# A change to a kernel

A Trainium2 kernel in Tile for eight cores. Each change is traced through the code before it is run; then its result is given, and at the end why.

## The kernel

This version passes the check below. Lines that stand in the diff are not repeated here, as marked.

~~~python
import numpy as np
import ml_dtypes
from concourse import mybir
BF = mybir.dt.bfloat16
F32 = mybir.dt.float32
I32 = mybir.dt.int32
AF = mybir.ActivationFunctionType
OP = mybir.AluOpType
AX = mybir.AxisListType
CORES = ("core_a", "core_b", "hbm")
GROUPS = [list(range(8))]
EPS = 1e-5
RSQRT_MAGIC = 0x5F3759DF
def input_shard_spec():
    return {
        "x": (CORES, None, None),
        "ctx_1024": (CORES, None, None),
        "L0_ffn_W1": (CORES, None),
        "L0_ffn_W2": (None, CORES),
    }
def _tables():
    inv = 1.0 / 10000.0 ** (np.arange(0, 16, 2, dtype=np.float32) / 16)
    ang = np.outer(np.arange(512, dtype=np.float32), inv)
    cos, sin = np.cos(ang).T, np.sin(ang).T
    c16, s16 = np.repeat(cos, 2, axis=0), np.repeat(sin, 2, axis=0)
    s16 = s16 * np.where(np.arange(16) % 2 == 0, -1.0, 1.0)[:, None]
# ... lines 27 to 47 stand in the diff
    def __init__(self, tc, ins, outs, pools):
# ... lines 49 to 55 stand in the diff
    def mm(self, key, out, lhsT, rhs, start, stop, **kw):
        r = self.nc.tensor.matmul(out, lhsT, rhs, start=start, stop=stop, skip_group_check=True, **kw)
        self._chain(key, r)
        return r
    def tr(self, key, out, in_, ident):
        r = self.nc.tensor.transpose(out, in_, ident)
        self._chain(key, r)
        return r
    def _chain(self, key, r):
        prev = self.last_mm.get(id(key))
        if prev is not None:
            self.tc.add_manual_dep(
                r.ins, prev.ins.name,
# ... lines 69 to 117 stand in the diff
        rope, small, low = _tables()
        t_rope = nc.inline_tensor(rope, name="rope_tab")
        t_small = nc.inline_tensor(small, name="small_tab")
        t_low = nc.inline_tensor(low, name="low_tab")
        A = "L0_attn_"
        X = "L0_xattn_"
        F = "L0_ffn_"
        def ld(eng, shape, src, name, dt=BF, sl=None):
# ... lines 126 to 227 stand in the diff
        self.tr(pt, pt[:], self.vec[:], self.ident[0:8, 0:8])
        self.gb = w.tile([128, 8], F32, name="gb")
        nc.vector.tensor_copy(self.gb[:], pt[:])
    def affine_T(self, out, ps, which):
        nc = self.nc
        for c in range(2):
            g = self.gb[:, 4 * which + c:4 * which + c + 1]
            b = self.gb[:, 4 * which + 2 + c:4 * which + 3 + c]
# ... lines 236 to 281 stand in the diff
        nc.vector.tensor_reduce(part[:, 0:1], self.ws1[:], axis=AX.X, op=OP.add, apply_absolute_value=True)
        nc.vector.tensor_reduce(part[:, 1:2], self.ws2[:].rearrange("p c f -> p (c f)"), axis=AX.X, op=OP.add,
# ... lines 284 to 289 stand in the diff
        self.mm(pt, pt[:], self.onesf[:], tot[:], True, True)
        thr = w.tile([128, 4], F32, name="thr")
        nc.vector.tensor_scalar(thr[:, 0:2], pt[:], 0.5 / 262144.0, 0.5e-8, op0=OP.mult, op1=OP.max)
        nc.vector.tensor_scalar(thr[:, 2:4], thr[:, 0:2], -1.0, None, op0=OP.mult)
        tern = w.tile([128, 512], BF, name="tern")
        neg = w.tile([128, 512], BF, name="neg")
        for k, s in ((0, self.ws1[:]), (1, self.ws2[:].rearrange("p c f -> p (c f)"))):
# ... lines 297 to 302 stand in the diff
            self.tr(pw, pw[:, s], tern[:, s], self.ident)
        mine = w.tile([128, 512], BF, name="mineW")
# ... lines 305 to 459 stand in the diff
            tc.psum_pool(name="ps", bufs=1) as ps:
        k = K(tc, ins, outs, (w, sb, ps))
# ... lines 462 to 484 stand in the diff
~~~

## The check

Each version is built for the chip and then run in the instruction-level simulator with its race detector on. The run must end, and the outputs must be finite and agree with the reference within bounds. A version can fail by a data race, a semaphore race, a deadlock, NaN or inf, wrong values, a read of memory that it has not written, or a refusal by the build. The simulator fills memory that was never written with NaN and refuses most reads of bytes that still belong to an earlier tile. Tile gives a tile its slot at its first write; tiles of one tag take their slots in the order in which the code first writes them, while other ready work may be reordered; a deadlock over slots is found when the kernel is built.

## Change 1, to the kernel above

~~~diff
--- before.py
+++ after.py
@@ -27,21 +27,23 @@
     tq = np.tile(np.concatenate([c16, s16]), (4, 1))
     tc_ = np.tile(c16, (8, 1))
     ts_ = np.tile(s16, (8, 1))
-    rope = np.stack([tq, tc_, ts_], axis=1).reshape(128, 1536)
+    rope = np.stack([tq, tc_, ts_], axis=1).reshape(128, 3, 2, 256).transpose(0, 2, 1, 3).reshape(128, 1536)
     p = np.arange(128)
     ident = np.eye(128)
-    sel = (p[:, None] // 64 == np.arange(2)[None]).astype(np.float64)
     blk = (p[:, None] // 64 == p[None] // 64).astype(np.float64)
-    small = np.concatenate([ident, blk, sel, np.ones((128, 2))], axis=1)
+    sel = np.zeros((128, 8, 16))
+    for c in range(8):
+        sel[p, c, 2 * c + p // 64] = 1.0
+    small = np.concatenate([ident, blk, sel.reshape(128, 128)], axis=1)
     exp_ = np.zeros((16, 8, 128))
     for c in range(8):
         for q in range(128):
             exp_[2 * c + q // 64, c, q] = 1.0
-    row = np.zeros((16, 4, 512))
-    for b in range(4):
-        for i in range(2):
-            row[2 * b + i, b, i * 256:(i + 1) * 256] = 1.0
-    low = np.concatenate([exp_.reshape(16, 1024), row.reshape(16, 2048)], axis=1)
+    row = np.zeros((16, 2, 512))
+    for b in range(2):
+        for i in range(4):
+            row[4 * b + i, b, i * 128:(i + 1) * 128] = 1.0
+    low = np.concatenate([exp_.reshape(16, 1024), row.reshape(16, 1024)], axis=1)
     bf = ml_dtypes.bfloat16
     return rope.astype(bf), small.astype(bf), low.astype(bf)
 class K:
@@ -49,7 +51,9 @@
         self.tc, self.nc, self.ins, self.out = tc, tc.nc, ins, outs[0]
         self.w, self.sb, self.ps = pools
         self.last_mm = {}
+        self.kept = []
         self.uid = 0
+        self.step = 0
     def name(self, s):
         self.uid += 1
         return f"{s}_{self.uid}"
@@ -69,49 +73,54 @@
                 mybir.DependencyInfo(mybir.DependencyClass.NoSync, mybir.DependencyReason.DATA),
                 reason="psum group order")
         self.last_mm[id(key)] = r
-    def bank(self, shape, dt=F32):
-        t = self.ps.tile(shape, dt, name=self.name("bk"), tag="mm", bufs=4)
-        self._keep(t)
+    def bank(self, shape, dt=F32, tag="mm", bufs=3):
+        t = self.ps.tile(shape, dt, name=self.name("bk"), tag=tag, bufs=bufs)
+        self.kept.append(t)
         return t
+    def warm(self, key, out, n):
+        for _ in range(n):
+            self.mm(key, out, self.filler[:, 0:128], self.filler[:, 0:out.shape[-1]], True, True)
     def wide(self, shape, dt=F32):
-        t = self.ps.tile(shape, dt, name=self.name("wd"), tag="sc", bufs=2)
-        self._keep(t)
-        return t
-    def _keep(self, t):
-        if not hasattr(self, "kept"):
-            self.kept = []
-        self.kept.append(t)
+        return self.bank(shape, dt, "sc", 2)
     def tmp(self, shape, dt, tag, bufs=2):
         return self.sb.tile(shape, dt, name=self.name(tag), tag=tag, bufs=bufs)
-    def rsqrt(self, out, v, n, p, tag):
-        nc = self.nc
-        h = self.tmp([p, n], I32, "rs_h" + tag)
+    def rsqrt_many(self, out, v, n, p, tag):
+        nc = self.nc
         y = self.tmp([p, n], F32, "rs_y" + tag)
         a = self.tmp([p, n], F32, "rs_a" + tag)
         b = self.tmp([p, n], F32, "rs_b" + tag)
-        nc.vector.tensor_scalar(h[:], v.bitcast(I32), 1, None, op0=OP.logical_shift_right)
-        nc.vector.tensor_scalar(y[:].bitcast(I32), h[:], -1.0, float(RSQRT_MAGIC), op0=OP.mult, op1=OP.add)
+        nc.vector.tensor_scalar(y[:].bitcast(I32), v.bitcast(I32), -0.5, float(RSQRT_MAGIC), op0=OP.mult, op1=OP.add)
         nc.vector.tensor_tensor(a[:], y[:], y[:], op=OP.mult)
         nc.vector.tensor_tensor(a[:], a[:], v, op=OP.mult)
         nc.vector.tensor_scalar(b[:], a[:], 0.375, -1.25, op0=OP.mult, op1=OP.add)
         nc.vector.tensor_tensor(b[:], b[:], a[:], op=OP.mult)
         nc.vector.scalar_tensor_tensor(out, b[:], 1.875, y[:], op0=OP.add, op1=OP.mult)
-    def stats(self, src, n, p, tag):
-        nc = self.nc
-        st = self.tmp([p, n, 6], F32, "st" + tag)
-        mv = self.tmp([p, n, 2], F32, "mv" + tag)
-        for i in range(n):
-            nc.vector.bn_stats(st[:, i, :], src[:, i, :])
-            nc.vector.bn_aggr(mv[:, i, :], st[:, i, :])
-        return mv
-    def inv_std(self, mv, n, p, tag):
-        v = self.tmp([p, n], F32, "ve" + tag)
-        r = self.tmp([p, n], F32, "ri" + tag)
-        self.nc.vector.tensor_scalar(v[:], mv[:, :, 1], 1.0, EPS, op0=OP.mult, op1=OP.add)
-        self.rsqrt(r[:], v[:], n, p, tag)
-        return r
-    def center(self, eng, out, src, mv, r, i, ri):
-        eng.tensor_scalar(out, src, mv[:, i, 0:1], r[:, ri:ri + 1], op0=OP.subtract, op1=OP.mult)
+    def rsqrt_one(self, out, v, p, tag):
+        nc = self.nc
+        s = self.tmp([p, 4], F32, "rs1" + tag, 4)
+        y, a, b = s[:, 0:1], s[:, 1:2], s[:, 2:3]
+        nc.vector.tensor_scalar(y.bitcast(I32), v.bitcast(I32), -0.5, float(RSQRT_MAGIC), op0=OP.mult, op1=OP.add)
+        nc.vector.tensor_scalar(a, y, v, y, op0=OP.mult, op1=OP.mult)
+        nc.vector.tensor_scalar(b, a, 0.375, -1.25, op0=OP.mult, op1=OP.add)
+        nc.vector.tensor_scalar(b, b, a, 1.875, op0=OP.mult, op1=OP.add)
+        nc.vector.tensor_scalar(out, b, y, None, op0=OP.mult)
+    def norm(self, src, p, tag, twice=False):
+        nc = self.nc
+        st = self.tmp([p, 6], F32, "st" + tag)
+        mv = self.tmp([p, 2], F32, "mv" + tag, 3)
+        v = self.tmp([p, 2], F32, "ve" + tag)
+        r = self.tmp([p, 2], F32, "ri" + tag, 3)
+        nc.vector.bn_stats(st[:], src)
+        nc.vector.bn_aggr(mv[:], st[:])
+        nc.vector.tensor_scalar(v[:, 0:1], mv[:, 1:2], 1.0, EPS, op0=OP.mult, op1=OP.add)
+        if not twice:
+            self.rsqrt_one(r[:, 0:1], v[:, 0:1], p, tag)
+            return mv[:, 0:1], r[:, 0:1]
+        nc.vector.tensor_scalar(v[:, 1:2], mv[:, 1:2], 1.0 + EPS, EPS * EPS, op0=OP.mult, op1=OP.add)
+        self.rsqrt_many(r[:], v[:], 2, p, tag)
+        return mv[:, 0:1], r[:, 0:1], r[:, 1:2]
+    def center(self, eng, out, src, mean, r):
+        eng.tensor_scalar(out, src, mean, r, op0=OP.subtract, op1=OP.mult)
     def load(self):
         nc, w = self.nc, self.w
         ins = {n: v[tuple(slice(None) for _ in v.shape)] for n, v in self.ins.items()}
@@ -126,102 +135,119 @@
             t = w.tile(shape, dt, name=name)
             eng.dma_start(out=t[:] if sl is None else t[sl], in_=src)
             return t
-        sy, ac, gp = nc.sync, nc.scalar, nc.gpsimd
-        self.xt = ld(sy, [128, 4, 256], ins["x"][0].rearrange("(t p) f -> p t f", p=128), "xt")
-        self.small = ld(ac, [128, 260], t_small[:, :], "small")
+        sy, ac = nc.sync, nc.scalar
+        self.xt = w.tile([128, 4, 256], BF, name="xt")
+        xv = ins["x"][0].rearrange("(t p) f -> p t f", p=128)
+        sy.dma_start(out=self.xt[:, 0:2, :], in_=xv[:, 0:2, :])
+        self.small = ld(ac, [128, 384], t_small[:, :], "small")
+        self.wb = w.tile([96, 256], BF, name="wb")
+        ac.dma_start(out=self.wb[0:64, :], in_=ins[A + "Wqb"])
+        ac.dma_start(out=self.wb[64:96, 0:128], in_=ins[A + "Wkvb"])
         self.wa = w.tile([128, 2, 96], BF, name="wa")
         sy.dma_start(out=self.wa[:, :, 0:64], in_=ins[A + "Wqa"].rearrange("(c p) f -> p c f", p=128))
         sy.dma_start(out=self.wa[:, :, 64:96], in_=ins[A + "Wkva"].rearrange("(c p) f -> p c f", p=128))
-        self.wb = w.tile([96, 256], BF, name="wb")
-        ac.dma_start(out=self.wb[0:64, :], in_=ins[A + "Wqb"])
-        ac.dma_start(out=self.wb[64:96, 0:128], in_=ins[A + "Wkvb"])
-        self.rope = ld(sy, [128, 3, 512], t_rope[:, :].rearrange("p (k t) -> p k t", k=3), "rope")
+        self.rope = w.tile([128, 2, 3, 256], BF, name="rope")
+        rv = t_rope[:, :].rearrange("p (h k t) -> p h k t", h=2, k=3)
+        sy.dma_start(out=self.rope[:, 0], in_=rv[:, 0])
+        sy.dma_start(out=self.xt[:, 2:4, :], in_=xv[:, 2:4, :])
         self.ctx = ld(sy, [64, 1, 256], ins["ctx_1024"].rearrange("o p f -> p o f"), "ctx")
+        sy.dma_start(out=self.rope[:, 1], in_=rv[:, 1])
         self.vec = w.tile([8, 128], BF, name="vec")
         for i, n in enumerate(("ln1_g", "ln1_b", "ln2_g", "ln2_b")):
-            gp.dma_start(out=self.vec[2 * i:2 * i + 2, :], in_=ins[X + n].rearrange("(c p) -> c p", p=128))
-        self.wk = ld(sy, [128, 2, 1024], ins[X + "wk"].rearrange("(c p) f -> p c f", p=128), "wk")
-        self.wv = ld(sy, [128, 2, 1024], ins[X + "wv"].rearrange("(c p) f -> p c f", p=128), "wv")
+            sy.dma_start(out=self.vec[2 * i:2 * i + 2, :], in_=ins[X + n].rearrange("(c p) -> c p", p=128))
         self.ws1 = ld(sy, [128, 256], ins[F + "W1"], "ws1")
         self.ws2 = ld(sy, [128, 2, 128], ins[F + "W2"].rearrange("(c p) f -> p c f", p=128), "ws2")
-        self.wo = ld(sy, [128, 8, 256], ins[X + "wo"].rearrange("(c p) f -> p c f", p=128), "wo")
+        self.wk = ld(sy, [128, 2, 1024], ins[X + "wk"].rearrange("(c p) f -> p c f", p=128), "wk")
         self.wout = ld(sy, [128, 2, 256], ins[A + "Wout"].rearrange("(c p) f -> p c f", p=128), "wout")
-        self.low = ld(gp, [16, 3072], t_low[:, :], "low")
         self.brow = w.tile([1, 4, 256], BF, name="brow")
         for i, n in enumerate((A + "bout", X + "bo", X + "b2", F + "b2")):
-            gp.dma_start(out=self.brow[0:1, i, :], in_=ins[n].rearrange("(o f) -> o f", o=1))
-        self.b1 = ld(gp, [8, 128], ins[X + "b1"].rearrange("(c p) -> c p", p=128), "b1")
-        self.fb1 = ld(gp, [8, 128], ins[F + "b1"].rearrange("(c p) -> c p", p=128), "fb1")
+            sy.dma_start(out=self.brow[0:1, i, :], in_=ins[n].rearrange("(o f) -> o f", o=1))
+        self.wv = ld(sy, [128, 2, 1024], ins[X + "wv"].rearrange("(c p) f -> p c f", p=128), "wv")
         self.wq = ld(sy, [128, 2, 1024], ins[X + "wq"].rearrange("(c p) f -> p c f", p=128), "wq")
+        self.wo = ld(sy, [128, 8, 256], ins[X + "wo"].rearrange("(c p) f -> p c f", p=128), "wo")
+        self.low = ld(sy, [16, 2048], t_low[:, :], "low")
+        self.b1 = ld(sy, [8, 128], ins[X + "b1"].rearrange("(c p) -> c p", p=128), "b1")
+        self.fb1 = ld(sy, [8, 128], ins[F + "b1"].rearrange("(c p) -> c p", p=128), "fb1")
         self.w1 = ld(sy, [128, 2, 1024], ins[X + "w1"].rearrange("(c p) f -> p c f", p=128), "w1")
         self.w2 = ld(sy, [128, 8, 256], ins[X + "w2"].rearrange("(c p) f -> p c f", p=128), "w2")
         self.ident = self.small[:, 0:128]
         self.blk = self.small[:, 128:256]
-        self.sel = self.small[:, 256:258]
+        self.sel = self.small[:, 256:384].rearrange("p (c h) -> p c h", c=8)
         self.ones = w.tile([128, 128], BF, name="ones")
         nc.gpsimd.memset(self.ones[:], 1.0)
         self.onesf = w.tile([128, 128], F32, name="onesf")
         nc.gpsimd.memset(self.onesf[:], 1.0)
-    def front(self):
+    def front_weights(self):
         nc, w = self.nc, self.w
-        wqx = w.tile([64, 4, 4, 2, 16], BF, name="wqx")
+        self.wqx = w.tile([64, 4, 4, 2, 16], BF, name="wqx")
         src = self.wb[0:64, :].rearrange("p (v g d) -> p g v d", v=4, g=4)
         src2 = self.wb[0:64, :].rearrange("p (v g d e) -> p g v d e", v=4, g=4, e=2)
-        for g in range(4):
-            nc.gpsimd.tensor_copy(wqx[:, g, :, 0, :], src[:, g])
-            dst = wqx[:, g, :, 1, :].rearrange("p v (d e) -> p v d e", e=2)
-            nc.gpsimd.tensor_copy(dst[:, :, :, 0], src2[:, g, :, :, 1])
-            nc.gpsimd.tensor_copy(dst[:, :, :, 1], src2[:, g, :, :, 0])
-        wkx = w.tile([96, 2, 4, 2, 16], BF, name="wkx")
+        dst = self.wqx[:].rearrange("p g v s (d e) -> p s e g v d", e=2)
         kv = self.wb[64:96, 0:128].rearrange("p (v d two) -> p v d two", v=4, two=2)
-        kv2 = self.wb[64:96, 0:128].rearrange("p (v d e two) -> p v d e two", v=4, e=2, two=2)
+        kv2 = self.wb[64:96, 0:128].rearrange("p (v d e two) -> p two e v d", v=4, e=2, two=2)
+        self.wkx = w.tile([96, 2, 4, 2, 16], BF, name="wkx")
+        kd = self.wkx[64:96].rearrange("p k v s (d e) -> p k e v s d", e=2)
+        nc.gpsimd.tensor_copy(self.wkx[64:96, 0], kv[:, :, :, 0].unsqueeze(2).to_broadcast([32, 4, 2, 16]))
         for e in range(2):
-            nc.gpsimd.tensor_copy(wkx[64:96, 0, :, e, :], kv[:, :, :, 0])
-            d = wkx[64:96, 1, :, e, :].rearrange("p v (d e) -> p v d e", e=2)
-            nc.gpsimd.tensor_copy(d[:, :, :, 0], kv2[:, :, :, 1, 0])
-            nc.gpsimd.tensor_copy(d[:, :, :, 1], kv2[:, :, :, 0, 0])
-        wvx = w.tile([96, 64], BF, name="wvx")
-        nc.gpsimd.tensor_copy(wvx[64:96, :].rearrange("p (v d) -> p v d", v=4), kv[:, :, :, 1])
-        mv = self.stats(self.xt, 4, 128, "a")
-        r = self.inv_std(mv, 4, 128, "a")
-        xn = self.tmp([128, 4, 256], BF, "xn", 1)
-        for t in range(4):
-            self.center(nc.vector, xn[:, t, :], self.xt[:, t, :], mv, r, t, t)
-        xT = w.tile([128, 2, 512], BF, name="xT")
-        pt = self.bank([128, 2, 512], BF)
-        for t in range(4):
+            nc.gpsimd.tensor_copy(kd[:, 1, e], kv2[:, 0, 1 - e].unsqueeze(2).to_broadcast([32, 4, 2, 8]))
+        nc.scalar.copy(self.wqx[:, :, :, 0, :], src)
+        for e in range(2):
+            nc.scalar.copy(dst[:, 1, e], src2[:, :, :, :, 1 - e])
+        self.wvx = w.tile([96, 64], BF, name="wvx")
+        nc.gpsimd.tensor_copy(self.wvx[64:96, :].rearrange("p (v d) -> p v d", v=4), kv[:, :, :, 1])
+        self.kT = [w.tile([128, 256], BF, name=f"kT{h}") for h in range(2)]
+        self.qT = [w.tile([128, 4, 256], BF, name=f"qT{h}") for h in range(2)]
+        self.V = [w.tile([128, 2, 4, 17], BF, name=f"V{h}") for h in range(2)]
+        for h in range(2):
+            nc.gpsimd.memset(self.V[h][:], 1.0)
+    def front(self, h):
+        nc = self.nc
+        xn = self.tmp([128, 2, 256], BF, "xn")
+        st = self.tmp([128, 2, 6], F32, "sta")
+        mv = self.tmp([128, 2, 2], F32, "mva")
+        v = self.tmp([128, 2], F32, "vea")
+        r = self.tmp([128, 2], F32, "ria")
+        for i in range(2):
+            nc.vector.bn_stats(st[:, i], self.xt[:, 2 * h + i, :])
+        for i in range(2):
+            nc.vector.bn_aggr(mv[:, i], st[:, i])
+        nc.vector.tensor_scalar(v[:], mv[:, :, 1], 1.0, EPS, op0=OP.mult, op1=OP.add)
+        self.rsqrt_many(r[:], v[:], 2, 128, "a")
+        for i in range(2):
+            self.center(nc.vector, xn[:, i, :], self.xt[:, 2 * h + i, :], mv[:, i, 0:1], r[:, i:i + 1])
+        yield
+        pt = self.bank([128, 2, 256], BF)
+        for i in range(2):
             for c in range(2):
-                self.tr(pt, pt[:, c, t * 128:(t + 1) * 128], xn[:, t, c * 128:(c + 1) * 128], self.ident)
-        for c in range(2):
-            nc.scalar.copy(xT[:, c, :], pt[:, c, :])
-        pa = self.bank([96, 512])
+                self.tr(pt, pt[:, c, i * 128:(i + 1) * 128], xn[:, i, c * 128:(c + 1) * 128], self.ident)
+        xT = self.tmp([128, 2, 256], BF, "xT")
+        nc.scalar.copy(xT[:], pt[:])
+        yield
+        pa = self.bank([96, 256])
         for c in range(2):
             self.mm(pa, pa[:], self.wa[:, c, :], xT[:, c, :], c == 0, c == 1)
-        aT = w.tile([96, 512], BF, name="aT")
+        aT = self.tmp([96, 256], BF, "aT")
         nc.scalar.copy(aT[:], pa[:])
-        self.kT = w.tile([128, 512], BF, name="kT")
-        kp = self.bank([128, 512])
-        ks = self.bank([128, 512])
-        for e, dst in ((0, kp), (1, ks)):
-            self.mm(dst, dst[:], wkx[64:96, e].rearrange("p v e d -> p (v e d)"), aT[64:96, :], True, True,
+        yield
+        pk = self.bank([128, 2, 256])
+        for e in range(2):
+            self.mm(pk, pk[:, e, :], self.wkx[64:96, e].rearrange("p v e d -> p (v e d)"), aT[64:96, :], True, True,
                     tile_position=(64, 0))
-        k0 = self.tmp([128, 512], F32, "k0", 1)
-        k1 = self.tmp([128, 512], F32, "k1", 1)
-        nc.vector.tensor_tensor(k0[:], kp[:], self.rope[:, 1, :], op=OP.mult)
-        nc.vector.tensor_tensor(k1[:], ks[:], self.rope[:, 2, :], op=OP.mult)
-        nc.vector.tensor_tensor(self.kT[:], k0[:], k1[:], op=OP.add)
-        self.qT = w.tile([128, 4, 512], BF, name="qT")
-        for g in range(4):
-            pq = self.bank([128, 512])
-            self.mm(pq, pq[:], wqx[:, g].rearrange("p v e d -> p (v e d)"), aT[0:64, :], True, True)
-            nc.vector.tensor_tensor(self.qT[:, g, :], pq[:], self.rope[:, 0, :], op=OP.mult)
-        self.V = w.tile([128, 4, 4, 17], BF, name="V")
-        nc.gpsimd.memset(self.V[:], 1.0)
-        pv = self.bank([128, 4, 64])
-        for t in range(4):
-            self.mm(pv, pv[:, t, :], aT[64:96, t * 128:(t + 1) * 128], wvx[64:96, :], t == 0, True,
+        k0 = self.tmp([128, 2, 256], F32, "k0")
+        nc.vector.tensor_tensor(k0[:], pk[:], self.rope[:, h, 1:3, :], op=OP.mult)
+        nc.vector.tensor_tensor(self.kT[h][:], k0[:, 0, :], k0[:, 1, :], op=OP.add)
+        for gg in range(2):
+            pq = self.bank([128, 2, 256])
+            for i in range(2):
+                self.mm(pq, pq[:, i, :], self.wqx[:, 2 * gg + i].rearrange("p v e d -> p (v e d)"), aT[0:64, :],
+                        True, True)
+            nc.vector.tensor_tensor(self.qT[h][:, 2 * gg:2 * gg + 2, :], pq[:],
+                                    self.rope[:, h, 0:1, :].to_broadcast([128, 2, 256]), op=OP.mult)
+        pv = self.bank([128, 2, 64])
+        for i in range(2):
+            self.mm(pv, pv[:, i, :], aT[64:96, i * 128:(i + 1) * 128], self.wvx[64:96, :], i == 0, True,
                     tile_position=(64, 0))
-        nc.scalar.copy(self.V[:, :, :, 0:16], pv[:].rearrange("p t (v d) -> p t v d", v=4))
+        nc.scalar.copy(self.V[h][:, :, :, 0:16], pv[:].rearrange("p t (v d) -> p t v d", v=4))
     def vectors(self):
         nc, w = self.nc, self.w
         pt = self.bank([128, 8], BF)
@@ -236,46 +262,57 @@
             nc.vector.tensor_scalar(out[:, c, :], ps[:, c, :], g, b, op0=OP.mult, op1=OP.add)
     def context(self):
         nc, w = self.nc, self.w
-        mv = self.stats(self.ctx, 1, 64, "c")
-        r = self.inv_std(mv, 1, 64, "c")
+        m, r = self.norm(self.ctx[:, 0, :], 64, "c")
         cn = self.tmp([64, 256], BF, "cn", 1)
-        self.center(nc.vector, cn[:], self.ctx[:, 0, :], mv, r, 0, 0)
+        self.center(nc.vector, cn[:], self.ctx[:, 0, :], m, r)
+        yield
         pt = self.bank([128, 2, 64], BF)
         for c in range(2):
             self.tr(pt, pt[:, c, :], cn[:, c * 128:(c + 1) * 128], self.ident[0:64, 0:64])
         cT = self.tmp([128, 2, 64], BF, "cT", 1)
         self.affine_T(cT, pt, 0)
-        pk = self.wide([64, 2, 512])
-        pv = self.wide([64, 2, 512])
-        for dst, wt in ((pk, self.wk), (pv, self.wv)):
-            for h in range(2):
-                for c in range(2):
-                    self.mm(dst, dst[:, h, :], cT[:, c, :], wt[:, c, h * 512:(h + 1) * 512], c == 0, c == 1)
-        sq = self.tmp([64, 1024], F32, "ksq", 1)
-        nc.scalar.activation(sq[:], pk[:].rearrange("p a b -> p (a b)"), AF.Square)
+        yield
+        kb = self.tmp([64, 16, 64], BF, "kb", 1)
+        vb = self.tmp([64, 1024], BF, "vb", 1)
+        sq = self.tmp([64, 16, 64], F32, "ksq", 1)
         ss = self.tmp([64, 16], F32, "kss", 1)
-        nc.vector.tensor_reduce(ss[:], sq[:].rearrange("p (h d) -> p h d", h=16), axis=AX.X, op=OP.add)
+        for h in range(2):
+            pk = self.bank([64, 512])
+            for c in range(2):
+                self.mm(pk, pk[:], cT[:, c, :], self.wk[:, c, h * 512:(h + 1) * 512], c == 0, c == 1)
+            hs = slice(8 * h, 8 * h + 8)
+            nc.vector.tensor_copy(kb[:, hs, :].rearrange("p h d -> p (h d)"), pk[:])
+            nc.gpsimd.tensor_tensor(sq[:, hs, :], kb[:, hs, :], kb[:, hs, :], op=OP.mult)
+            nc.vector.tensor_reduce(ss[:, hs], sq[:, hs, :], axis=AX.X, op=OP.add)
+            pv = self.bank([64, 512])
+            for c in range(2):
+                self.mm(pv, pv[:], cT[:, c, :], self.wv[:, c, h * 512:(h + 1) * 512], c == 0, c == 1)
+            nc.vector.tensor_copy(vb[:, h * 512:(h + 1) * 512], pv[:])
+            if h == 0:
+                yield
         nc.vector.tensor_scalar(ss[:], ss[:], 1e-24, None, op0=OP.max)
         rk = self.tmp([64, 16], F32, "krk", 1)
-        self.rsqrt(rk[:], ss[:], 16, 64, "k")
+        self.rsqrt_many(rk[:], ss[:], 16, 64, "k")
         kn = self.tmp([64, 1024], BF, "kn", 1)
-        nc.vector.tensor_tensor(kn[:].rearrange("p (h d) -> p h d", h=16),
-                                pk[:].rearrange("p a (h d) -> p (a h) d", h=8),
+        nc.vector.tensor_tensor(kn[:].rearrange("p (h d) -> p h d", h=16), kb[:],
                                 rk[:].unsqueeze(2).to_broadcast([64, 16, 64]), op=OP.mult)
-        vb = self.tmp([64, 1024], BF, "vb", 1)
-        nc.scalar.copy(vb[:], pv[:].rearrange("p a b -> p (a b)"))
-        pm = self.wide([128, 8, 128])
-        for c in range(8):
-            s = slice(c * 128, (c + 1) * 128)
-            self.mm(pm, pm[:, c, :], vb[:, s], kn[:, s], True, True)
+        yield
         mt = self.tmp([128, 8, 128], BF, "mt", 1)
-        nc.vector.tensor_tensor(mt[:], pm[:], self.blk.unsqueeze(1).to_broadcast([128, 8, 128]), op=OP.mult)
+        for h in range(2):
+            pm = self.bank([128, 4, 128])
+            for i in range(4):
+                s = slice((4 * h + i) * 128, (4 * h + i + 1) * 128)
+                self.mm(pm, pm[:, i, :], vb[:, s], kn[:, s], True, True)
+            nc.vector.tensor_tensor(mt[:, 4 * h:4 * h + 4, :], pm[:], self.blk.unsqueeze(1).to_broadcast([128, 4, 128]),
+                                    op=OP.mult)
+            yield
         self.G = w.tile([128, 8, 256], BF, name="G")
         for b in range(4):
             pg = self.bank([128, 2, 256])
             for i in range(2):
                 self.mm(pg, pg[:, i, :], mt[:, 2 * b + i, :], self.wo[:, 2 * b + i, :], True, True)
             nc.vector.tensor_copy(self.G[:, 2 * b:2 * b + 2, :], pg[:])
+            yield
     def ternary(self, cc):
         nc, w = self.nc, self.w
         part = w.tile([128, 2], F32, name="part")
@@ -284,6 +321,7 @@
                                 apply_absolute_value=True)
         inc = cc.remote_dma_broadcast_einops(self.parts[:], part[:], remote_sem=cc.sems[0], repeat="R p f -> S p R f")
         cc.wait_inc(cc.sems[0], inc, acquire=[self.parts[:]])
+        yield
         tot = w.tile([128, 2], F32, name="tot")
         nc.vector.tensor_reduce(tot[:], self.parts[:].rearrange("p r k -> p k r"), axis=AX.X, op=OP.add)
         pt = self.bank([128, 2])
@@ -297,6 +335,7 @@
             sl = slice(k * 256, (k + 1) * 256)
             nc.vector.tensor_scalar(neg[:, sl], s, thr[:, 2 + k:3 + k], None, op0=OP.is_lt)
             nc.vector.scalar_tensor_tensor(tern[:, sl], s, thr[:, k:k + 1], neg[:, sl], op0=OP.is_gt, op1=OP.subtract)
+        yield
         pw = self.bank([128, 512], BF)
         for c in range(4):
             s = slice(c * 128, (c + 1) * 128)
@@ -305,155 +344,164 @@
         nc.vector.tensor_copy(mine[:], pw[:])
         inc = cc.remote_dma_broadcast_einops(self.wt[:], mine[:], remote_sem=cc.sems[1], repeat="R p f -> S p R f")
         cc.wait_inc(cc.sems[1], inc, acquire=[self.wt[:]])
-    def attention(self, tiles, on):
-        nc = self.nc
-        for ti, t in enumerate(tiles):
-            po = self.bank([128, 16, 17])
-            blocks = [(g, j) for g in range(4) for j in range(t + 1)]
-            first = True
-            for p in range(2):
-                for ch in range(t + 1):
-                    sc = self.wide([128, 2, 512])
-                    for b in range(4):
-                        g, j = blocks[4 * ch + b]
-                        for kk in range(2):
-                            kv = 2 * p + kk
-                            rows = slice(32 * kv, 32 * kv + 32)
-                            self.mm(sc, sc[:, kk, b * 128:(b + 1) * 128], self.kT[rows, j * 128:(j + 1) * 128],
-                                    self.qT[rows, g, t * 128:(t + 1) * 128], b == 0, True,
-                                    tile_position=(32 * kv, 0))
-                    pT = self.tmp([128, 2, 4, 128], BF, "pT", 4)
-                    nc.scalar.activation(pT[:], sc[:].rearrange("p k (b q) -> p k b q", b=4), AF.Exp, scale=0.25)
-                    diag = [b for b in range(4) if blocks[4 * ch + b][1] == t]
-                    step = diag[1] - diag[0] if len(diag) > 1 else 1
-                    dv = pT[:, :, diag[0]:diag[-1] + 1:step, :]
-                    nc.gpsimd.affine_select(out=dv, in_=dv, pattern=[[0, 2], [0, len(diag)], [1, 128]],
-                                            compare_op=OP.is_ge, fill=0.0, base=0, channel_multiplier=-1)
-                    for kk in range(2):
-                        for b in range(4):
-                            g, j = blocks[4 * ch + b]
-                            kv = 2 * p + kk
-                            self.mm(po, po[:, kv * 4 + g, :], pT[:, kk, b, :], self.V[:, j, kv, :], first, j == t)
-                            first = False
-            rl = self.tmp([128, 16], F32, "rl")
-            nc.vector.reciprocal(rl[:], po[:, :, 16])
-            nc.vector.tensor_tensor(on[:, ti, :].rearrange("p (h d) -> p h d", h=16), po[:, :, 0:16],
-                                    rl[:].unsqueeze(2).to_broadcast([128, 16, 16]), op=OP.mult)
-    def rows_T(self, src, n, key):
-        pt = self.bank([128, 2, n * 128], BF)
-        for i in range(n):
-            for c in range(2):
-                self.tr(pt, pt[:, c, i * 128:(i + 1) * 128], src[:, i, c * 128:(c + 1) * 128], self.ident)
+    def scores(self, t, p, ch):
+        nc = self.nc
+        blocks = [(g, j) for g in range(4) for j in range(t + 1)][4 * ch:4 * ch + 4]
+        sc = self.wide([128, 2, 512])
+        self.warm(sc, sc[:, 0, :], (3, 2, 2, 2, 2, 2, 1, 1, 1)[self.step] if self.step < 9 else 0)
+        self.step += 1
+        for b, (g, j) in enumerate(blocks):
+            for kk in range(2):
+                kv = 2 * p + kk
+                rows = slice(32 * kv, 32 * kv + 32)
+                self.mm(sc, sc[:, kk, b * 128:(b + 1) * 128],
+                        self.kT[j // 2][rows, (j % 2) * 128:(j % 2 + 1) * 128],
+                        self.qT[t // 2][rows, g, (t % 2) * 128:(t % 2 + 1) * 128], b == 0, True,
+                        tile_position=(32 * kv, 0))
+        pT = self.tmp([128, 2, 4, 128], BF, "pT", 4)
+        self.last_exp = nc.scalar.activation(pT[:], sc[:].rearrange("p k (b q) -> p k b q", b=4), AF.Exp, scale=0.25)
+        diag = [b for b in range(4) if blocks[b][1] == t]
+        step = diag[1] - diag[0] if len(diag) > 1 else 1
+        dv = pT[:, :, diag[0]:diag[-1] + 1:step, :]
+        nc.gpsimd.affine_select(out=dv, in_=dv, pattern=[[0, 2], [0, len(diag)], [1, 128]],
+                                compare_op=OP.is_ge, fill=0.0, base=0, channel_multiplier=-1)
+        return blocks, pT
+    def weigh(self, po, t, p, blocks, pT, first):
+        for kk in range(2):
+            kv = 2 * p + kk
+            for b, (g, j) in enumerate(blocks):
+                self.mm(po, po[:, kv * 4 + g, :], pT[:, kk, b, :], self.V[j // 2][:, j % 2, kv, :], first, j == t)
+                first = False
+    def attention(self):
+        steps = [(t, p, ch) for t in range(4) for p in range(2) for ch in range(t + 1)]
+        ahead = self.scores(*steps[0])
+        for i, (t, p, ch) in enumerate(steps):
+            now, ahead = ahead, self.scores(*steps[i + 1]) if i + 1 < len(steps) else None
+            if (p, ch) == (0, 0):
+                po = self.bank([128, 16, 17], tag="po", bufs=1)
+            self.weigh(po, t, p, *now, (p, ch) == (0, 0))
+            if (p, ch) == (1, t):
+                self.finish(po, t)
+            yield
+    def finish(self, po, t):
+        nc = self.nc
+        rl = self.tmp([128, 16], F32, "rl")
+        nc.vector.reciprocal(rl[:], po[:, :, 16])
+        nc.vector.tensor_tensor(self.on[t][:].rearrange("p (h d) -> p h d", h=16), po[:, :, 0:16],
+                                rl[:].unsqueeze(2).to_broadcast([128, 16, 16]), op=OP.mult)
+    def rows_T(self, src):
+        pt = self.bank([128, 2, 128], BF)
+        for c in range(2):
+            self.tr(pt, pt[:, c, :], src[:, c * 128:(c + 1) * 128], self.ident)
         return pt
-    def project(self, lhs, rhs, nk, bias, n):
-        po = self.bank([128, n, 256])
-        for i in range(n):
-            self.mm(po, po[:, i, :], self.ones[0:1, :], self.brow[0:1, bias, :], True, False)
-            for c in range(nk):
-                self.mm(po, po[:, i, :], lhs(c, i), rhs(c), False, c == nk - 1)
+    def project(self, lhs, rhs, nk, bias):
+        po = self.bank([128, 256])
+        self.mm(po, po[:], self.ones[0:1, :], self.brow[0:1, bias, :], True, False)
+        for c in range(nk):
+            self.mm(po, po[:], lhs(c), rhs(c), False, c == nk - 1)
         return po
-    def mlp(self, xT, up, b1, down, bias, n, hT):
-        nc = self.nc
-        m = n * 128
-        for b in range(4):
-            ph = self.bank([128, 2, m])
-            bsel = self.low[0:8, 1024 + b * 512:1024 + (b + 1) * 512].rearrange("p (i m) -> p i m", i=2)
-            self.mm(ph, ph[:], b1[0:8, :], bsel[:, :, 0:m], True, False)
-            for i in range(2):
+    def mlp(self, xT, up, b1, down, bias):
+        nc = self.nc
+        hT = self.tmp([128, 8, 128], BF, "hT", 4)
+        ph = self.wide([128, 2, 4, 128])
+        for b in range(2):
+            bsel = self.low[0:8, 1024 + b * 512:1024 + (b + 1) * 512].rearrange("p (i m) -> p i m", i=4)
+            self.mm(ph, ph[:, b], b1[0:8, :], bsel, True, False)
+            for i in range(4):
                 for c in range(2):
-                    self.mm(ph, ph[:, i, :], up(c, 2 * b + i), xT[:, c, :], False, c == 1)
-            nc.scalar.activation(hT[:, 2 * b:2 * b + 2, :], ph[:], AF.Gelu)
-        return self.project(lambda c, i: hT[:, c, i * 128:(i + 1) * 128], down, 8, bias, n)
-    def dense(self, tiles, on, y):
-        nc = self.nc
-        n = len(tiles)
-        m = n * 128
-        t0 = tiles[0]
-        step = tiles[1] - tiles[0] if n > 1 else 1
-        pt = self.rows_T(on, n, "o")
-        oT = self.tmp([128, 2, m], BF, "oT")
+                    self.mm(ph, ph[:, b, i, :], up(c, 4 * b + i), xT[:, c, :], False, c == 1)
+            g = nc.scalar.activation(hT[:, 4 * b:4 * b + 4, :], ph[:, b], AF.Gelu)
+            self.tc.add_manual_dep(
+                g.ins, self.last_exp.ins.name,
+                mybir.DependencyInfo(mybir.DependencyClass.NoSync, mybir.DependencyReason.DATA),
+                reason="one table switch")
+        return hT
+    def dense(self, t, y, late):
+        nc = self.nc
+        pt = self.rows_T(self.on[t])
+        oT = self.tmp([128, 2, 128], BF, "oT")
         nc.vector.tensor_copy(oT[:], pt[:])
-        p1 = self.project(lambda c, i: oT[:, c, i * 128:(i + 1) * 128], lambda c: self.wout[:, c, :], 2, 0, n)
-        x1 = self.tmp([128, n, 256], F32, "x1")
-        for i in range(n):
-            nc.vector.tensor_tensor(x1[:, i, :], p1[:, i, :], self.xt[:, tiles[i], :], op=OP.add)
-        mv = self.stats(x1, n, 128, "d")
-        v2 = self.tmp([128, 2, n], F32, "v2")
-        nc.vector.tensor_scalar(v2[:, 0, :], mv[:, :, 1], 1.0, EPS, op0=OP.mult, op1=OP.add)
-        nc.vector.tensor_scalar(v2[:, 1, :], mv[:, :, 1], 1.0 + EPS, EPS * EPS, op0=OP.mult, op1=OP.add)
-        r2 = self.tmp([128, 2, n], F32, "r2")
-        self.rsqrt(r2[:].rearrange("p a b -> p (a b)"), v2[:].rearrange("p a b -> p (a b)"), 2 * n, 128, "d")
-        rr = r2[:].rearrange("p a b -> p (a b)")
-        Q = self.tmp([128, n, 256], F32, "Q")
-        qh = self.tmp([128, n, 256], BF, "qh")
-        for i in range(n):
-            self.center(nc.vector, qh[:, i, :], x1[:, i, :], mv, rr, i, n + i)
-        for i in range(n):
-            self.center(nc.gpsimd, Q[:, i, :], x1[:, i, :], mv, rr, i, i)
-        pt = self.rows_T(qh, n, "q")
-        qnT = self.tmp([128, 2, m], BF, "qnT")
+        yield
+        p1 = self.project(lambda c: oT[:, c, :], lambda c: self.wout[:, c, :], 2, 0)
+        x1 = self.tmp([128, 256], F32, "x1", 4)
+        nc.vector.tensor_tensor(x1[:], p1[:], self.xt[:, t, :], op=OP.add)
+        m, r1, r2 = self.norm(x1[:], 128, "d", twice=True)
+        Q = self.tmp([128, 256], F32, "Q", 4)
+        qh = self.tmp([128, 256], BF, "qh", 3)
+        self.center(nc.vector, qh[:], x1[:], m, r2)
+        self.center(nc.gpsimd, Q[:], x1[:], m, r1)
+        yield
+        pt = self.rows_T(qh)
+        qnT = self.tmp([128, 2, 128], BF, "qnT", 3)
         self.affine_T(qnT, pt, 0)
-        hq = self.tmp([128, 8, m], BF, "hq")
-        sq = self.tmp([128, 8, m], BF, "sq")
-        for b in range(4):
-            pq = self.bank([128, 2, m])
-            for i in range(2):
+        yield
+        hq = self.tmp([128, 8, 128], BF, "hq", 3)
+        sq = self.tmp([128, 8, 128], BF, "sq", 3)
+        for b in range(2):
+            pq = self.bank([128, 4, 128])
+            for i in range(4):
+                f = 4 * b + i
                 for c in range(2):
-                    f = 2 * b + i
                     self.mm(pq, pq[:, i, :], self.wq[:, c, f * 128:(f + 1) * 128], qnT[:, c, :], c == 0, c == 1)
-            nc.vector.tensor_copy(hq[:, 2 * b:2 * b + 2, :], pq[:])
-            nc.scalar.activation(sq[:, 2 * b:2 * b + 2, :], pq[:], AF.Square)
-        pss = self.bank([128, n, 16])
-        for i in range(n):
-            for c in range(8):
-                self.mm(pss, pss[:, i, 2 * c:2 * c + 2], sq[:, c, i * 128:(i + 1) * 128], self.sel,
-                        i == 0 and c == 0, True)
-        ss = self.tmp([128, n * 16], F32, "ss")
-        nc.vector.tensor_scalar(ss[:], pss[:].rearrange("p a b -> p (a b)"), 1e-24, None, op0=OP.max)
-        rq = self.tmp([128, n, 16], BF, "rq")
-        self.rsqrt(rq[:].rearrange("p a b -> p (a b)"), ss[:], n * 16, 128, "q")
-        pr = self.bank([16, m], BF)
-        for i in range(n):
-            self.tr(pr, pr[:, i * 128:(i + 1) * 128], rq[:, i, :], self.ident)
-        rT = self.tmp([16, m], BF, "rT")
-        nc.vector.tensor_copy(rT[:], pr[:])
-        for b in range(4):
-            pb = self.bank([128, 2, m])
-            for i in range(2):
-                f = 2 * b + i
+            bs = slice(4 * b, 4 * b + 4)
+            if late:
+                nc.vector.tensor_copy(hq[:, bs, :], pq[:])
+                nc.scalar.activation(sq[:, bs, :], pq[:], AF.Square)
+            else:
+                nc.vector.tensor_copy(hq[:, bs, :], pq[:])
+                nc.gpsimd.tensor_tensor(sq[:, bs, :], hq[:, bs, :], hq[:, bs, :], op=OP.mult)
+        yield
+        pss = self.bank([16, 128])
+        for c in range(8):
+            self.mm(pss, pss[:], self.sel[:, c, :], sq[:, c, :], c == 0, c == 7)
+        ss = self.tmp([16, 128], F32, "ss")
+        nc.vector.tensor_scalar(ss[:], pss[:], 1e-24, None, op0=OP.max)
+        rT = self.tmp([16, 128], BF, "rT", 3)
+        self.rsqrt_many(rT[:], ss[:], 128, 16, "q")
+        yield
+        qn = self.tmp([128, 8, 128], BF, "qn", 3)
+        for b in range(2):
+            pb = self.bank([128, 4, 128])
+            for i in range(4):
+                f = 4 * b + i
                 self.mm(pb, pb[:, i, :], self.low[0:16, f * 128:(f + 1) * 128], rT[:], True, True)
-            nc.vector.tensor_tensor(sq[:, 2 * b:2 * b + 2, :], pb[:], hq[:, 2 * b:2 * b + 2, :], op=OP.mult)
-        p2 = self.project(lambda c, i: sq[:, c, i * 128:(i + 1) * 128], lambda c: self.G[:, c, :], 8, 1, n)
-        x2 = self.tmp([128, n, 256], F32, "x2")
+            nc.vector.tensor_tensor(qn[:, 4 * b:4 * b + 4, :], pb[:], hq[:, 4 * b:4 * b + 4, :], op=OP.mult)
+        yield
+        p2 = self.project(lambda c: qn[:, c, :], lambda c: self.G[:, c, :], 8, 1)
+        x2 = self.tmp([128, 256], F32, "x2", 4)
         nc.vector.tensor_tensor(x2[:], p2[:], Q[:], op=OP.add)
-        xs = self.tmp([128, n, 256], F32, "xs")
+        xs = self.tmp([128, 256], F32, "xs", 4)
         nc.gpsimd.tensor_tensor(xs[:], x2[:], x1[:], op=OP.add)
-        mv = self.stats(x2, n, 128, "e")
-        r = self.inv_std(mv, n, 128, "e")
-        xh = self.tmp([128, n, 256], BF, "xh")
-        for i in range(n):
-            self.center(nc.vector, xh[:, i, :], x2[:, i, :], mv, r, i, i)
-        pt = self.rows_T(xh, n, "x2")
-        xT = self.tmp([128, 2, m], BF, "xTd")
+        m, r = self.norm(x2[:], 128, "e")
+        xh = self.tmp([128, 256], BF, "xh", 3)
+        self.center(nc.vector, xh[:], x2[:], m, r)
+        yield
+        pt = self.rows_T(xh)
+        xT = self.tmp([128, 2, 128], BF, "xTd", 4)
         self.affine_T(xT, pt, 1)
-        hT = self.tmp([128, 8, m], BF, "hT")
-        p3 = self.mlp(xT, lambda c, f: self.w1[:, c, f * 128:(f + 1) * 128], self.b1,
-                      lambda c: self.w2[:, c, :], 2, n, hT)
-        x3 = self.tmp([128, n, 256], F32, "x3")
+        yield
+        hT = self.mlp(xT, lambda c, f: self.w1[:, c, f * 128:(f + 1) * 128], self.b1, lambda c: self.w2[:, c, :], 2)
+        yield
+        p3 = self.project(lambda c: hT[:, c, :], lambda c: self.w2[:, c, :], 8, 2)
+        x3 = self.tmp([128, 256], F32, "x3", 4)
         nc.vector.tensor_tensor(x3[:], p3[:], xs[:], op=OP.add)
-        mv = self.stats(x3, n, 128, "f")
-        r = self.inv_std(mv, n, 128, "f")
-        xh = self.tmp([128, n, 256], BF, "xh")
-        for i in range(n):
-            self.center(nc.vector, xh[:, i, :], x3[:, i, :], mv, r, i, i)
-        pt = self.rows_T(xh, n, "x3")
-        xT = self.tmp([128, 2, m], BF, "xTd")
+        m, r = self.norm(x3[:], 128, "f")
+        xh = self.tmp([128, 256], BF, "xh2", 3)
+        self.center(nc.vector, xh[:], x3[:], m, r)
+        yield
+        pt = self.rows_T(xh)
+        xT = self.tmp([128, 2, 128], BF, "xTe", 3)
         nc.vector.tensor_copy(xT[:], pt[:])
-        hT = self.tmp([128, 8, m], BF, "hT")
-        p4 = self.mlp(xT, lambda c, f: self.wt[:, f, c * 128:(c + 1) * 128], self.fb1,
-                      lambda c: self.wt[:, c, 256:512], 3, n, hT)
-        for i in range(n):
-            nc.vector.tensor_tensor(y[i][:], p4[:, i, :], x3[:, i, :], op=OP.add)
+        yield
+        hT = self.mlp(xT, lambda c, f: self.wt[:, f, c * 128:(c + 1) * 128], self.fb1,
+                      lambda c: self.wt[:, c, 256:512], 3)
+        yield
+        p4 = self.project(lambda c: hT[:, c, :], lambda c: self.wt[:, c, 256:512], 8, 3)
+        nc.vector.tensor_tensor(y[:], p4[:], x3[:], op=OP.add)
+def run(gen, n=1):
+    for _ in range(n):
+        if next(gen, "end") == "end":
+            return
 def kernel(tc, ins, outs):
     nc = tc.nc
     with tc.sbuf_pool(name="w", bufs=1) as w, tc.sbuf_pool(name="sb", bufs=2) as sb, \
@@ -462,23 +510,45 @@
         k.load()
         k.parts = w.tile([128, 8, 2], F32, name="parts")
         k.wt = w.tile([128, 8, 512], BF, name="wt")
-        k.front()
-        k.vectors()
-        units = [(3, 0), (2, 1)]
-        ons = [w.tile([128, 2, 256], BF, name=f"on{u}") for u in range(2)]
-        with tc.collective(replica_groups=GROUPS, shared_outs=[k.parts[:], k.wt[:]], sems=2) as cc:
-            k.context()
-            k.ternary(cc)
-        k.attention(units[0], ons[0])
-        k.attention(units[1], ons[1])
+        k.on = [w.tile([128, 256], BF, name=f"on{t}") for t in range(4)]
         ev = [w.tile([128, 8, 256], BF, name=f"ev{t}") for t in range(4)]
-        with tc.collective(replica_groups=GROUPS, shared_outs=[e[:] for e in ev], sems=4) as cc:
-            for u, tiles in enumerate(units):
-                ys = [w.tile([128, 256], BF, name=f"y{t}") for t in tiles]
-                k.dense(tiles, ons[u], ys)
-                for i, t in enumerate(tiles):
-                    inc = cc.remote_dma_broadcast_einops(ev[t][:], ys[i][:], remote_sem=cc.sems[t],
-                                                         repeat="R p f -> S p R f")
-                    cc.wait_inc(cc.sems[t], inc, acquire=[ev[t][:]])
-        for t in (3, 0, 2, 1):
-            nc.sync.dma_start(out=k.out[:, t * 128:(t + 1) * 128, :].rearrange("r p f -> p r f"), in_=ev[t][:])
+        ys = [w.tile([128, 256], BF, name=f"y{t}") for t in range(4)]
+        with tc.collective(replica_groups=GROUPS, shared_outs=[k.parts[:], k.wt[:]] + [e[:] for e in ev],
+                           sems=6) as cc:
+            k.filler = w.tile([128, 512], BF, name="filler")
+            nc.vector.memset(k.filler[:], 0.0)
+            k.front_weights()
+            d = [k.dense(t, ys[t], t == 3) for t in range(4)]
+            gens = {"F": k.front(0), "f": k.front(1), "a": k.attention(), "c": k.context(), "n": k.ternary(cc)}
+            at = [0] * 4
+            last = 13
+            def send(t):
+                inc = cc.remote_dma_broadcast_einops(ev[t][:], ys[t][:], remote_sem=cc.sems[2 + t],
+                                                     repeat="R p f -> S p R f")
+                cc.wait_inc(cc.sems[2 + t], inc, acquire=[ev[t][:]])
+                nc.sync.dma_start(out=k.out[:, t * 128:(t + 1) * 128, :].rearrange("r p f -> p r f"), in_=ev[t][:])
+            def go(seq):
+                for ch in seq.replace(" ", ""):
+                    if ch in "0123":
+                        t = int(ch)
+                        if at[t] <= last:
+                            run(d[t])
+                            at[t] += 1
+                            if at[t] > last:
+                                send(t)
+                    elif ch == "v":
+                        k.vectors()
+                    else:
+                        run(gens[ch])
+            order = tc.manual_schedule(engines={mybir.EngineType.PE})
+            order.__enter__()
+            for n in (10, 3, 3, 5):
+                wa = k.wide([128, 2, 512])
+                k.warm(wa, wa[:, 0, :], n)
+                go("F")
+            go("f v n a f a f a f 0 a c a c 0 c a c")
+            go("0a c a 1 n a 0c ca 1 0a cn a c1 0a c 1a c 0a 1c a 0n a 1 2a 01 a 21 a 12 a 2 a")
+            go("a")
+            for i in range(last + 1):
+                go("3210")
+            order.__exit__(None, None, None)
~~~

### Trace

1. Hunks in order.
 - `_tables`: rope becomes [p,h,k,t], `sel` becomes [128,8,16], `row` becomes (16,2,512).
 - `K`: `bank` takes tag "mm" with 3 bufs, `wide` is tag "sc" with 2, `warm` is new, rsqrt is split in two, and `norm` replaces `stats`/`inv_std`.
 - `load`: gpsimd loads move to sync; `xt` and `rope` load in halves.
 - `front` becomes `front_weights` plus a generator per half, with `kT`, `qT`, `V` per half.
 - `context`, `ternary`, `attention` and `dense` become generators; `po` has its own tag with 1 buf.
 - `kernel`: one collective with sems=6, a PE manual order, and strings that interleave the generators.

2. Does PSUM fit? "mm" is 3 banks. "sc" is 2 tiles of [128,2,512] F32, 4 KiB each, so 4 banks. "po" is 16*17*4 = 1088 bytes, so 1 bank. 3+4+1 = 8, exactly the eight banks. The largest "mm" tile, [128,4,128] F32, is 2 KiB.

3. Do the constants match their readers?
 - `small` is 128+128+128 = 384, matching `ld(ac, [128, 384]`. `low` is 1024+1024 = 2048, matching `[16, 2048]`.
 - In `mlp`, b=1, i=2 reads row 6, columns 256..383 of block 1, so it picks `b1[6]`, chunk 4b+i = 6.
 - Rope index 0 is tq and 1:3 are tc, ts. `pk[:, 0]` times tc plus `pk[:, 1]` times ts is the former sum.
 - `sel[p, c, 2c + p//64]` puts head 2c or 2c+1 on output partitions 0..15. Eight matmuls accumulate, start only at c == 0, and unselected heads add zero. `rT` then feeds `low[0:16, ...]` without a transpose.

4. Weight copies. `dst[:, 1, e]` is [64,4,4,8], fed by `src2[..., 1 - e]`, so slot 0 takes element 1, as before. `kd[:, 1, e]` is [32,4,2,8] from a broadcast of [32,4,1,8]. All have at most three free dims and stay on their own partitions. GpSimd operands here are SBUF only.

5. Is the new arithmetic equal? The seed multiplies the integer view by -0.5 and adds the magic number. The Trainium skill states that VectorE computes in fp32, so large integers round, by tens of counts near 1e9. That is negligible beside the seed's own error. `rsqrt_one` forms y*v*y, then b = 0.375a - 1.25, then b*a + 1.875, then times y: the same polynomial. Its pointer scalars are all F32. With `twice`, column 0 (r1) goes to `Q` and column 1 (r2) to `qh`, matching indices i and n+i. Columns left unwritten in the single case are never read.

6. Do written bits hold? `scores` runs `warm` on bank 0 of `sc` first, setting its bits. The b == 0 matmul of each kk then starts, clearing its own bank; b = 1..3 have start False on clear columns and overwrite. kk 0 and 1 are different row tiles but different banks, which the skill's collision rule requires. `warm` uses all 128 rows, so no row tile runs beside it on separate rows. In `weigh` only (p,ch) == (0,0), kk=0, b=0 starts. Later (kv,g) columns overwrite first, then add. `pk[:, e, :]` starts twice in one bank, but nothing accumulates there and a start leaves the data.

7. Are generator products written before use? `F` needs four runs (three yields) and gets four.
 - First string: f v n a1 f a2 f a3 f 0(1) a4 c1 a5 c2 0(2) c3 a6 c4. Four f runs end `front(1)` before a4. Scores for t=2 have index 6 and are emitted at a6. `finish` for t=0 is at a2, before 0(1). `v` precedes c2, the first `affine_T`.
 - Second string: 0(3) a7 c5 a8 1(1) n2 a9 0(4) c6 c7 a10 1(2) 0(5) a11 c8 n3 a12 c9 1(3) 0(6) a13 c10 1(4) a14 c11 0(7). t=1 finishes at a6, before 1(1).
 - `context` yields after center, cT, h == 0, kn, two mt and four G writes, so the tenth run writes the last G. c10 precedes 0(7), the first reader of `self.G`. This is close but ordered.
 - n3 fills `wt`, and its first reader is run 12, in the final rounds. t=2 finishes at a12, before 2(1); t=3 at a20, before 3(1).

8. Does `last = 13` fit? `dense` has 12 yields, so run 13 writes `y` and run 14 is empty. `at[t] > last` holds at 14, so `send` follows the write. The closing loop gives 14 rounds, enough even for tile 3. Each send has its own semaphore, `cc.sems[2 + t]`, apart from 0 and 1.

9. Can slots deadlock with PE in code order? A sufficient test is whether tile i of a tag is last used before tile i+bufs is first written.
 - Every "mm" tile is read inside the run that writes it. `po` is read by `finish` before the next (0,0).
 - `sc` is read by its Exp or Gelu at once; the four `wa` tiles have only PE accesses and are released after them.
 - `pT`: at most two live, 4 bufs.
 - `hq` (3): by this test 3(4) needs 0(6) done, much earlier. `oT` (2): by this test 2(1) needs 0(2), and 3(1) needs 1(2), both earlier.
 - `hT` (4): first writes are 0(9), 1(9), 1(12), 0(12), 2(9). By this test the fifth needs 0(10), round 1, while 2(9) is in round 5.
 - `qh`, `qnT`, `sq`, `rT`, `qn`, `xh`, `xh2`, `xTe` live one run. `x1`, `Q`, `x2`, `xs`, `x3` have one tile per t and 4 bufs.
 The earliest unissued instruction is therefore always able to go. Gelu's extra edge points to an already emitted `last_exp`, so no cycle arises.

10. Moved loads: `vec`, `brow`, `low`, `b1`, `fb1` now use sync. The skill says a casting DMA must come from GpSimd. `low` is bf16 by `_tables`. The dtypes of the vector inputs stand outside the printed lines; x and the matrices already went through sync or scalar into BF tiles, which suggests that all inputs are bf16. This stays a small residue.

11. Merged collective: `ev` tiles are separate `w` tiles, listed in `shared_outs`. The output DMA follows `cc.wait_inc(..., acquire=[ev[t][:]])`. All cores send in the same order, 1, 0, 2, 3, and no send waits on a later receive. How the builder treats an ordinary DMA inside the collective is not shown.

12. Weighing: no certain fault was found. The riskiest new access is the read of `self.G` at 0(7), closed by c10 in "0a c 1a c 0a". The remaining risks are unseen input dtypes for the sync loads and the builder's handling of the manual order and the wider collective. The forecast is a pass.

Verdict before the run: it passes the check (chance of passing: 77 in 100).

### Result

The version passed the check.

## Why change 1 passed

A near version read memory that it had not written, or went out of bounds:

~~~text
concourse.bass_interp.WorkerFailure: Worker process crashed during simulation: 1 (exit code 1), 2 (exit code 1), 3 (exit code 1), 4 (exit code 1), 5 (exit code 1), 7 (exit code 1), 8 (exit code 1)
Worker 1 raised RuntimeError: Attempt to read data for sbuf tensor G_743 (id: 140) accessed memory that's uninitialized
(The other workers' errors are in this exception's `raised`, and on stderr.)
~~~

From that version to this one:

~~~diff
--- before.py
+++ after.py
@@ -54,4 +54,5 @@
         self.kept = []
         self.uid = 0
+        self.step = 0
     def name(self, s):
         self.uid += 1
@@ -77,4 +78,7 @@
         self.kept.append(t)
         return t
+    def warm(self, key, out, n):
+        for _ in range(n):
+            self.mm(key, out, self.filler[:, 0:128], self.filler[:, 0:out.shape[-1]], True, True)
     def wide(self, shape, dt=F32):
         return self.bank(shape, dt, "sc", 2)
@@ -345,4 +349,6 @@
         blocks = [(g, j) for g in range(4) for j in range(t + 1)][4 * ch:4 * ch + 4]
         sc = self.wide([128, 2, 512])
+        self.warm(sc, sc[:, 0, :], (3, 2, 2, 2, 2, 2, 1, 1, 1)[self.step] if self.step < 9 else 0)
+        self.step += 1
         for b, (g, j) in enumerate(blocks):
             for kk in range(2):
@@ -510,4 +516,6 @@
         with tc.collective(replica_groups=GROUPS, shared_outs=[k.parts[:], k.wt[:]] + [e[:] for e in ev],
                            sems=6) as cc:
+            k.filler = w.tile([128, 512], BF, name="filler")
+            nc.vector.memset(k.filler[:], 0.0)
             k.front_weights()
             d = [k.dense(t, ys[t], t == 3) for t in range(4)]
@@ -533,7 +541,14 @@
                     else:
                         run(gens[ch])
-            go("FFFF f v n a f a f a f 0 a c a c 0 c a c")
-            go("0a c a 1 n a 0c a 1 0a cn a 1 0a c 1a c 0a 1c a 0n a 1 2a 01 a 21 a 12 a 2 a")
+            order = tc.manual_schedule(engines={mybir.EngineType.PE})
+            order.__enter__()
+            for n in (10, 3, 3, 5):
+                wa = k.wide([128, 2, 512])
+                k.warm(wa, wa[:, 0, :], n)
+                go("F")
+            go("f v n a f a f a f 0 a c a c 0 c a c")
+            go("0a c a 1 n a 0c ca 1 0a cn a c1 0a c 1a c 0a 1c a 0n a 1 2a 01 a 21 a 12 a 2 a")
             go("a")
             for i in range(last + 1):
                 go("3210")
+            order.__exit__(None, None, None)
~~~

The weakest place is the order of two generators. `self.project(lambda c: qn[:, c, :], lambda c: self.G[:, c, :], 8, 1)` in run 7 of `dense` reads all eight chunks of `G`, and `context` writes two chunks per run, the last two in its run 10.

The near version's second string held `0c a 1 0a cn a 1 0a c 1a c 0a`. Counted over both strings, only nine `c` runs come before the seventh `0`, and the tenth comes in the following `1c`. `G[:, 6:8, :]` therefore had no writer in code order ahead of the read. The message names `G_743` as uninitialized; it names no instruction pair, but `context` runs 7 to 9 had written the other six chunks, so only these two had no writer.

This version has `0c ca` and `c1`, two more `c` runs. The tenth stands in `0a c 1a`, after the sixth `0` and before the seventh, and an eleventh, which resumes after the last yield and writes nothing, also precedes it. With the writer traced first, Tile has a dependence to enforce.

The deciding rule comes from the code and the message: Tile orders a read after writes already traced, and does not bring a later write forward. In the earlier passing kernel `k.context()` ran whole before any `dense`. The `warm` lines and the manual PE order do not write `G`. No run shows the new string without them.

The trace in hindsight. The forecast was right. Step 7 decided it: it placed the tenth `context` run before 0(7), the same read that failed in the near version, and called it "close but ordered".

Step 9 is false where it says `qh`, `qnT` and the others "live one run": `qh` is written in run 2 and read by `rows_T(qh)` in run 3, and `qnT` is written in run 3 and read in run 4. Three slots still cover that.

Step 10 guessed the dtypes of the vector inputs, which stand outside the printed lines, from the loads of x and the matrices, and step 11 left the output DMA inside the collective open. The pass settles both for this version in the build and the simulator; a chip run is not run.

To carry over. When phases become generators driven by a hand-written string, count the runs of each producer up to its last write and check that they all stand in the string before the consumer's run that reads the whole buffer.
